# A change to a kernel

A Trainium2 kernel in Tile. Each change is traced through the code before it is run; then its result is given, and at the end why.

## The inputs

From the reference program:

~~~python
kernel_name = 'mk_macaron_d1_jaxref_r8_2745a8'
_drawn_inputs = setup_inputs
def setup_inputs(seed: int=0):
    np.random.seed(seed)
    _w = jnp.asarray
    def _L0_attn_setup():
        import jax, jax.numpy as jnp
        import numpy as np
        import math
        HIDDEN = 256
        NUM_HEADS = 16
        HEAD_SIZE = HIDDEN // NUM_HEADS
        BATCH = 2
        SEQ = 256
        key = jax.random.key(seed)
        k_x, k_wq, k_bq, k_wo, k_bo = jax.random.split(key, 5)
        scale_in = 1.0 / math.sqrt(HIDDEN)
        return {'x': jax.random.normal(k_x, (BATCH, SEQ, HIDDEN), dtype=jnp.float32), 'Wqkv': jax.random.normal(k_wq, (HIDDEN, 3 * HIDDEN), dtype=jnp.float32) * scale_in, 'bqkv': jax.random.normal(k_bq, (3 * HIDDEN,), dtype=jnp.float32) * 0.01, 'Wo': jax.random.normal(k_wo, (HIDDEN, HIDDEN), dtype=jnp.float32) * scale_in, 'bo': jax.random.normal(k_bo, (HIDDEN,), dtype=jnp.float32) * 0.01}
    _L0_attn_in = _L0_attn_setup()
    def _L0_ffn_setup():
        import jax, jax.numpy as jnp
        import numpy as np
        HIDDEN = 256
        N_EXPERTS = 8
        N_SHARED = 2
        TOP_K = 2
        MOE_FF = 176
        SHARED_FF = N_SHARED * MOE_FF
        SCALE = 2.5
        BATCH, SEQ = (2, 128)
        key = jax.random.key(seed)
        ks = jax.random.split(key, 8)
        s = 0.02
        return {'hidden_states': jax.random.normal(ks[0], (BATCH, SEQ, HIDDEN), jnp.float32), 'gate_w': jax.random.normal(ks[1], (N_EXPERTS, HIDDEN), jnp.float32) * s, 'shared_wg': jax.random.normal(ks[2], (SHARED_FF, HIDDEN), jnp.float32) * s, 'shared_wu': jax.random.normal(ks[3], (SHARED_FF, HIDDEN), jnp.float32) * s, 'shared_wd': jax.random.normal(ks[4], (HIDDEN, SHARED_FF), jnp.float32) * s, 'exp_wg': jax.random.normal(ks[5], (N_EXPERTS, MOE_FF, HIDDEN), jnp.float32) * s, 'exp_wu': jax.random.normal(ks[6], (N_EXPERTS, MOE_FF, HIDDEN), jnp.float32) * s, 'exp_wd': jax.random.normal(ks[7], (N_EXPERTS, HIDDEN, MOE_FF), jnp.float32) * s}
    _L0_ffn_in = _L0_ffn_setup()
    _d = {'L0_attn_x': _L0_attn_in['x'], 'L0_attn_Wqkv': _L0_attn_in['Wqkv'], 'L0_attn_bqkv': _L0_attn_in['bqkv'], 'L0_attn_Wo': _L0_attn_in['Wo'], 'L0_attn_bo': _L0_attn_in['bo'], 'L0_ffn_gate_w': _L0_ffn_in['gate_w'], 'L0_ffn_shared_wg': _L0_ffn_in['shared_wg'], 'L0_ffn_shared_wu': _L0_ffn_in['shared_wu'], 'L0_ffn_shared_wd': _L0_ffn_in['shared_wd'], 'L0_ffn_exp_wg': _L0_ffn_in['exp_wg'], 'L0_ffn_exp_wu': _L0_ffn_in['exp_wu'], 'L0_ffn_exp_wd': _L0_ffn_in['exp_wd']}
    _x0 = _d['L0_attn_x']
    _d['L0_attn_x'] = jax.random.normal(jax.random.fold_in(jax.random.key(seed), 1), (4, 512, 256), dtype=_x0.dtype)
    del _x0
    return _d
def setup_inputs(seed=0):
    import zlib
    import numpy as np
    out = dict(_drawn_inputs(seed))
    spreads = {}
    factors = {'L0_attn_bqkv': 4.878,
     'L0_attn_bo': 5.872,
     'L0_ffn_gate_w': 8.569,
     'L0_ffn_shared_wg': 2.893,
     'L0_ffn_shared_wu': 2.862,
     'L0_ffn_shared_wd': 2.857,
     'L0_ffn_exp_wg': 2.721,
     'L0_ffn_exp_wu': 2.692,
     'L0_ffn_exp_wd': 2.679}
    for name, (base, spread) in spreads.items():
        noise = np.random.default_rng([zlib.crc32(name.encode()), seed]).standard_normal(out[name].shape)
        drawn = base * np.exp(spread * noise) if base else spread * noise
        out[name] = jnp.asarray(drawn.astype(out[name].dtype))
    for name, factor in factors.items():
        out[name] = (out[name] * factor).astype(out[name].dtype)
    return out
~~~

## The kernel

This version passes the check below. Parts that the changes do not touch are left out, as marked.

~~~python
from contextlib import ExitStack
import concourse.bass as bass
import concourse.tile as tile
from concourse import mybir
from concourse.masks import make_causal_mask, make_identity, make_lower_triangular
from concourse._compat import with_exitstack
F32 = mybir.dt.float32
I32 = mybir.dt.int32
U32 = mybir.dt.uint32
PE = mybir.EngineType.PE
SP = mybir.EngineType.SP
AF = mybir.ActivationFunctionType
ALU = mybir.AluOpType
AX = mybir.AxisListType
PSUM = bass.MemoryType.PSUM
DRAM = bass.MemoryType.DRAM
P = 128
B = 4
S = 512
D = 256
NT = S // P
# ... lines 22 to 26 left out
E = 8
FE = 176
FS = 352
NC = 3
G2 = 2 * FE
FR = FE - P
HP = P // 2
T = B * S
# ... lines 35 to 43 stand in the diff
MASKED = -10000.0
DROP = -1e30
BIG = 3e38
def rows_of(c):
    return min(P, FS - c * P)
@with_exitstack
def macaron(ctx: ExitStack, tc: tile.TileContext, x_in, wqkv_in, bqkv_in, wo_in, bo_in, gate_in,
            swg_in, swu_in, swd_in, egu_in, ewd_in, out):
    nc = tc.nc
    const = ctx.enter_context(tc.tile_pool(name="const", bufs=1))
    work = ctx.enter_context(tc.tile_pool(name="work", bufs=2))
    dram = ctx.enter_context(tc.tile_pool(name="dram", bufs=1, space=DRAM))
    ps = ctx.enter_context(tc.tile_pool(name="ps", bufs=2, space=PSUM))
    ctx.enter_context(tc.manual_schedule())
    def bank(name, tag, bufs=3):
        return ps.tile([P, S], F32, tag=tag, name=name, bufs=bufs)
    def dense(name):
        return bank(name, "dense", 2)
    xs = [const.tile([P, NT, D], F32, name=f"x{b}") for b in range(B)]
    def load_x(b, eng):
        eng.dma_start(out=xs[b], in_=x_in[b].rearrange("(n p) d -> p n d", p=P))
    gw = const.tile([P, KD, E], F32, name="gw")
    wsg = const.tile([P, KD, FS], F32, name="wsg")
    wsu = const.tile([P, KD, FS], F32, name="wsu")
    wsd = const.tile([P, NC, D], F32, name="wsd")
    wgu = const.tile([P, KD, E * G2], F32, name="wgu")
    wd = const.tile([P, 2, E * D], F32, name="wd")
    wqkv = const.tile([P, KD, 3 * D], F32, name="wqkv")
    wo = const.tile([P, KD, D], F32, name="wo")
    bv = const.tile([P, KD], F32, name="bv")
    bo = const.tile([P, D], F32, name="bo")
    bqk = const.tile([P, 2, NH], F32, name="bqk")
# ... lines 76 to 95 left out
    ident = const.tile([P, P], F32, name="ident")
    make_identity(nc, ident)
    power = const.tile([P, NT], F32, name="power")
    nc.vector.memset(power, -0.5)
    desc = const.tile([P, E], F32, name="desc")
    for e in range(E):
        nc.vector.memset(desc[:, e:e + 1], float(E - e))
    triangle = const.tile([P, S], F32, name="triangle")
    nc.gpsimd.memset(triangle, 0.0)
    make_causal_mask(nc, triangle[:, S - P:S], mask_val=DROP)
    later = const.tile([P, P], F32, name="later")
    make_lower_triangular(nc, later, val=1.0, diag=False)
    onward = const.tile([P, P], F32, name="onward")
    nc.gpsimd.tensor_copy(onward, later)
    nc.gpsimd.memset(onward[0:1, :], 1.0)
    ones = const.tile([P, P], F32, name="ones")
    nc.gpsimd.memset(ones, 1.0)
    nfloor = const.tile([P, NT], F32, name="nfloor")
    nc.gpsimd.memset(nfloor, -MASKED)
    nc.gpsimd.affine_select(
        out=nfloor, in_=nfloor, compare_op=ALU.not_equal, fill=BIG,
        base=-(S - 1), pattern=[[P, NT]], channel_multiplier=1,
    )
    def numbers(pool, name, pattern, base=0, channel=0):
        t = pool.tile([P] + [n for _, n in pattern], F32, name=name)
        nc.gpsimd.iota(t, pattern=pattern, base=base, channel_multiplier=channel,
                       allow_small_or_imprecise_dtypes=True)
        return t
# ... lines 124 to 129 stand in the diff
    nc.gpsimd.memset(blank, 0.0)
    nc.gpsimd.iota(blank[:, D:D + 1], pattern=[[0, 1]], base=T, channel_multiplier=1,
                   allow_small_or_imprecise_dtypes=True)
    nc.gpsimd.memset(blank[:, D + 1:D + 2], -1.0)
    ticked = const.tile([1, 1], F32, name="ticked")
# ... lines 135 to 141 stand in the diff
    spread = [const.tile([P, NT, 4, 32], F32, name=f"spread{v}") for v in range(2)]
    own = const.tile([P, 2], F32, name="own")
    extra = const.tile([P, 2], F32, name="extra")
    qscale = const.tile([P, 2], F32, name="qscale")
    qbias = const.tile([P, 2, NH], F32, name="qbias")
    kbias = const.tile([P, 2, NH], F32, name="kbias")
    def blanks():
# ... lines 149 to 152 left out
    def constants():
        spare = work.tile([P, S], F32, tag="h", name="spare", bufs=NC + 1)
        pb = dense("pb")[:, 0:D]
        for k in range(KD):
            wide = spare[:, k * P:(k + 1) * P]
            nc.vector.tensor_scalar(wide, ones, bv[:, k:k + 1], None, ALU.mult)
            nc.tensor.matmul(pb, lhsT=wide, rhs=wo[:, k, :], start=(k == 0), stop=(k == KD - 1))
        nc.vector.tensor_tensor(bo, bo, pb, ALU.add)
        blocks = ident.rearrange("p (r c) -> p r c", c=32)
        for v in range(2):
            nc.vector.tensor_reduce(own[:, v:v + 1], blocks[:, :, 16 * v:16 * v + 16], AX.XY, ALU.add)
            at0 = 16 * (1 - v)
            nc.vector.tensor_reduce(extra[:, v:v + 1], blocks[:, :, at0:at0 + 1], AX.XY, ALU.add)
        nc.vector.tensor_scalar(qscale, extra, -0.25, 0.25, ALU.mult, ALU.add)
        for v in range(2):
            nc.vector.tensor_scalar(qbias[:, v], bqk[:, 0], qscale[:, v:v + 1], None, ALU.mult)
            nc.vector.tensor_scalar(
                kbias[:, v], bqk[:, 1], own[:, v:v + 1], extra[:, v:v + 1], ALU.mult, ALU.add
            )
    stats, roots, shifts, normed = {}, {}, {}, {}
    def measure(b, tiles=range(NT)):
        if tiles[0] == 0:
            stats[b] = work.tile([P, NT, 2], F32, tag="mv", name="mv", bufs=4)
        for t in tiles:
            st = work.tile([P, 6], F32, tag="st", name="st", bufs=4)
            nc.vector.bn_stats(st, xs[b][:, t, :])
            nc.vector.bn_aggr(stats[b][:, t, :], st)
    def root(b):
        rs = work.tile([P, NT], F32, tag="rs", name="rs", bufs=4)
        nc.gpsimd.tensor_scalar(rs, stats[b][:, :, 1], EPS, None, ALU.add)
        nc.gpsimd.tensor_tensor(rs, rs, power, ALU.pow)
        roots[b] = rs
    def offset(b):
        shift = work.tile([P, NT], F32, tag="nmr", name="nmr", bufs=4)
        nc.vector.scalar_tensor_tensor(shift, stats[b][:, :, 0], -1.0, roots[b], ALU.mult, ALU.mult)
        shifts[b] = shift
    def scale(b, tiles=range(NT), pool=None):
        if tiles[0] == 0:
            normed[b] = (pool or work).tile([P, NT, W], F32, tag="xn", name="xn", bufs=4 if pool else 2)
        for t in tiles:
            nc.scalar.activation(
                normed[b][:, t, 0:D], xs[b][:, t, :], AF.Identity,
                bias=shifts[b][:, t:t + 1], scale=roots[b][:, t:t + 1],
            )
    def transposed(src, k, dst):
        pt = dense("pt")
        for t in range(NT):
# ... lines 200 to 207 stand in the diff
        tc.add_to_no_dep_group(group, ins)
        members.append(ins)
    def tick():
        nc.gpsimd.memset(ticked, 0.0)
    def after(ins, others):
        for o in others:
            tc.add_manual_dep(ins, o.name, SYNC, reason="rows written through indices")
    def small(tag, shape=(P, NT, E), pool=None):
        if pool:
            return pool.tile(list(shape), F32, tag=f"{tag}w", name=tag)
        return work.tile(list(shape), F32, tag=tag, name=tag)
    def over(v, n):
        return v.unsqueeze(2).to_broadcast([P, n, E])
    def logits(bs, b, half):
        if b == bs[0] and half == 0:
            pl = dense("pl")[:, 0:len(bs) * NT * E]
            tops[bs] = {"pl": pl.rearrange("p (t e) -> p t e", e=E)}
        pl = tops[bs]["pl"]
        for t in (2 * half, 2 * half + 1):
            for k in range(KD):
                nc.tensor.matmul(
                    pl[:, bs.index(b) * NT + t, :],
# ... lines 230 to 232 left out
    def sigmoid(bs, i, pool=None):
        r = tops[bs]
        if i == 0:
            r["sc"] = small("r_sc", (P, len(bs) * NT, E), pool)
            nc.vector.tensor_scalar(r["sc"], r["pl"], -80.0, None, ALU.max)
            nc.scalar.activation(r["sc"], r["sc"], AF.Exp, scale=-1.0)
        else:
            nc.vector.tensor_scalar(r["sc"], r["sc"], 1.0, None, ALU.add)
            nc.vector.reciprocal(r["sc"], r["sc"])
    def top(bs, n, pool=None):
        r, nt = tops[bs], len(bs) * NT
        if n == 0:
            r["best"] = small("r_best", (P, 2, nt), pool)
            r["hot"] = small("r_hot", (P, 2, nt, E), pool)
            src = r["sc"]
        else:
            src = small("r_rest", (P, nt, E), pool)
            nc.vector.scalar_tensor_tensor(src, r["hot"][:, 0], -4.0, r["sc"], ALU.mult, ALU.add)
        m = r["best"][:, n]
        nc.vector.tensor_reduce(m, src, AX.X, ALU.max)
        eq = small("r_eq", (P, nt, E), pool)
        nc.vector.tensor_tensor(eq, src, over(m, nt), ALU.is_equal)
        nc.vector.tensor_tensor(eq, eq, desc.unsqueeze(1).to_broadcast([P, nt, E]), ALU.mult)
        km = r[n] = small(f"r_km{n}", (P, nt), pool)
        nc.vector.tensor_reduce(km, eq, AX.X, ALU.max)
        nc.vector.tensor_tensor(r["hot"][:, n], eq, over(km, nt), ALU.is_equal)
        if n == 1:
            r["both"] = small("r_both", (P, nt, E), pool)
            nc.vector.tensor_tensor(r["both"], r["hot"][:, 0], r["hot"][:, 1], ALU.add)
            for i, b in enumerate(bs):
                own = slice(i * NT, (i + 1) * NT)
                tops[b] = {
                    "best": r["best"][:, :, own], "hot": r["hot"][:, :, own],
# ... lines 266 to 278 stand in the diff
        nc.gpsimd.memset(xn[:, :, D + 2:W], 0.0)
        nc.gpsimd.tensor_copy(xn[:, :, D], token[:, NT * b:NT * (b + 1)])
# ... lines 281 to 287 stand in the diff
        nc.tensor.matmul(pp, lhsT=later, rhs=both.rearrange("p t e -> p (t e)"), start=True, stop=False)
        nc.tensor.matmul(pp, lhsT=ones, rhs=cum.rearrange("p t e -> p (t e)"), start=False, stop=True)
        row = small("r_row")
        nc.vector.tensor_tensor(row, pp.rearrange("p (t e) -> p t e", e=E), first_row, ALU.add)
        sel = small("r_sel", (P, 2, NT, E))
        nc.vector.tensor_tensor(sel, r["hot"], row.unsqueeze(1).to_broadcast([P, 2, NT, E]), ALU.mult)
        dest = small("r_dest", (P, 2, NT))
        nc.vector.tensor_reduce(dest, sel, AX.X, ALU.add)
        at = r["at"] = work.tile([P, 2, NT], U32, tag="r_at", name="r_at")
        nc.vector.tensor_copy(at, dest)
    def gate(group, b):
        best = tops[b]["best"]
        den = small("r_den", (P, NT))
        nc.vector.scalar_tensor_tensor(den, best[:, 0], 1e-20, best[:, 1], ALU.add, ALU.add)
        rec = small("r_rec", (P, NT))
        nc.vector.reciprocal(rec, den)
        g = work.tile([P, 2, NT], F32, tag="gate", name="gate", bufs=B + 1)
        nc.vector.scalar_tensor_tensor(
            g, best, 0.5 * SCALE, rec.unsqueeze(1).to_broadcast([P, 2, NT]), ALU.mult, ALU.mult
        )
        gates[group, b] = g
    def send(group, b, i):
        t, n = i // 2, i % 2
        at = tops[b]["at"]
        tick()
        apart(f"moved{group}", moves[group], nc.gpsimd.indirect_dma_start(
            out=dispatched[group][:], out_offset=bass.IndirectOffsetOnAxis(ap=at[:, n, t:t + 1], axis=0),
            in_=normed[b][:, t, :], in_offset=None,
        ).ins)
    def value(ap, engine, top):
        return nc.values_load(
# ... lines 319 to 354 stand in the diff
        past = small("past", (P, nb, E))
# ... lines 356 to 366 stand in the diff
        gu_i = small("gu", (P, nb), I32, True)
        nc.vector.tensor_scalar(gu_i, ex, E - 1.0, float(G2), ALU.min, ALU.mult)
        d_i = small("d", (P, nb), I32, True)
# ... lines 370 to 378 stand in the diff
        for hb in hbs:
            nc.vector.memset(hb[:, 1], 0.0)
        def load(p):
            g, js = pairs[p]
# ... lines 383 to 390 stand in the diff
                o = value(tables[g][2][0:1, js[1]:js[1] + 1], SP, (E - 1) * D)
                nc.sync.dma_start(out=wr[HP:HP + FR], in_=ewd_in[P:FE, bass.ds(o, D)])
        def turn_rows(p):
            g, js = pairs[p]
            xb, n, j = xbs.pop(p), len(js), js[0]
            pt = bank("xt", "b").rearrange("p (i k q) -> p i k q", i=2, k=KD)
            for i in range(n):
                for k in range(KD):
                    nc.tensor.transpose(pt[:, i, k], xb[:, i, k * P:(k + 1) * P], ident)
            xT = fp.tile([P, 2, KD, P], F32, tag="xT", name="xT", bufs=2)
            nc.scalar.copy(xT[:, 0:n], pt[:, 0:n])
            xTs[p] = xT
            second = fp.tile([P, 2], F32, tag="second", name="second", bufs=3)
            nc.vector.tensor_tensor(
                second[:, 0:n], xb[:, 0:n, D + 1], tables[g][3][:, j:j + n], ALU.not_equal
            )
            to = fp.tile([P, 2], U32, tag="to", name="to", bufs=6)
            nc.vector.scalar_tensor_tensor(
                to[:, 0:n], second[:, 0:n], float(T), xb[:, 0:n, D], ALU.mult, ALU.add
            )
            ids[p] = to
        def gate_up(p):
            g, js = pairs[p]
            xT, n = xTs.pop(p), len(js)
            a = fp.tile([P, 2, FE], F32, tag="ab", name="ab", bufs=2)
            hb = hbs[p % 2]
            gus = []
            for i, j in enumerate(js):
                gu = bank("gu", "a")
                gus.append(gu)
                o = value(tables[g][1][0:1, j:j + 1], PE, (E - 1) * G2)
                for k in range(KD):
                    nc.tensor.matmul(
                        gu[:, 0:G2], lhsT=xT[:, i, k], rhs=wgu[:, k, bass.ds(o, G2)],
# ... lines 425 to 428 left out
            for i, gu in enumerate(gus):
                for c, lo, hi in ((2 * i, 0, P), (1, P, FE)):
                    at = i * HP if c == 1 else 0
                    nc.vector.tensor_tensor(
                        hb[:, c, at:at + hi - lo], a[:, i, lo:hi], gu[:, FE + lo:FE + hi], ALU.mult
                    )
        def turn_hidden(p):
            hb, n = hbs[p % 2], len(pairs[p][1])
# ... lines 437 to 439 left out
            hT = fp.tile([P, 3, P], F32, tag="hT", name="hT", bufs=2)
            nc.vector.tensor_copy(hT[:, 0:n + 1], pt[:, 0:n + 1])
            hTs[p] = hT
        def down(p):
            g, js = pairs[p]
            hT, n, to = hTs.pop(p), len(js), ids.pop(p)
            pys = [bank("yb", "b")[:, 0:D] for _ in js]
            os = [value(tables[g][2][0:1, j:j + 1], PE, (E - 1) * D) for j in js]
            for i, o in enumerate(os):
                nc.tensor.matmul(pys[i], lhsT=hT[:, 2 * i], rhs=wd[:, 0, bass.ds(o, D)], start=True, stop=False)
            rests = [wd[0:FR, 1, bass.ds(os[0], D)]]
            if n > 1:
                rests.append(wrs.pop(p)[HP:HP + FR])
            for i, rest in enumerate(rests):
                r = slice(i * HP, i * HP + FR)
                nc.tensor.matmul(pys[i], lhsT=hT[r, 1], rhs=rest, start=False, stop=True)
            y = fp.tile([P, 2, D], F32, tag="yb", name="yb", bufs=3)
# ... lines 457 to 464 stand in the diff
        for p in range(AHEAD):
            load(p)
        for s in range(N + 3):
            if s + AHEAD < N:
                load(s + AHEAD)
            for f, p in ((turn_rows, s), (gate_up, s - 1), (turn_hidden, s - 2), (down, s - 3)):
                if 0 <= p < N:
                    f(p)
            for f, *args in beside.get(s, ()):
                f(*args)
    fetched = {}
    def fetch(group, b, pool=None, both=False, parts=((0, 1), (2, 3))):
        ys = fetched[group, b] = (pool or work).tile(
            [P, 2, NT, D], F32, tag="ys", name="ys", bufs=B if pool else 1
        )
        for ts in parts:
            for n in range(2):
                lo, size = n * T + b * S + ts[0] * P, len(ts) * P
                ins = (nc.scalar if both and n else nc.sync).dma_start(
                    out=ys[:, n, ts[0]:ts[-1] + 1],
                    in_=returned[group][lo:lo + size, :].rearrange("(t p) d -> p t d", p=P),
                ).ins
                after(ins, backs[group])
    def merge(group, b, t):
        for n in range(2):
            nc.vector.scalar_tensor_tensor(
                xs[b][:, t], fetched[group, b][:, n, t], gates[group, b][:, n, t:t + 1], xs[b][:, t],
                ALU.mult, ALU.add,
            )
    def weighted(group, b, i):
        t, n = i // 2, i % 2
        y = fetched[group, b][:, n, t]
        nc.scalar.mul(y, y, gates[group, b][:, n, t:t + 1])
    def joined(group, b, i):
        t, n = i // 2, i % 2
        nc.gpsimd.tensor_tensor(xs[b][:, t], xs[b][:, t], fetched[group, b][:, n, t], ALU.add)
    def store(b, q):
        nc.sync.dma_start(
            out=out[b, 2 * q * P:(2 * q + 2) * P, :].rearrange("(n p) d -> p n d", p=P),
            in_=xs[b][:, 2 * q:2 * q + 2],
        )
    hs, pending, waiting = {}, [], []
    UNITS = NC + 2
    def shared(b, i, silu, ring):
        xnT = rowsT[b]
        if i < NC:
            c, m = i, rows_of(i)
            gs = []
            def products(n):
                w = (wsg, wsu)[n]
                gs.append(bank("gs", "a"))
                for k in range(KD):
                    nc.tensor.matmul(
                        gs[-1][:m], lhsT=w[:, k, c * P:c * P + m], rhs=xnT[:, k, :],
                        start=(k == 0), stop=(k == KD - 1),
                    )
            def gated():
                h = hs[b, c] = work.tile([P, S], F32, tag="h", name="h", bufs=NC + 1)
                if silu:
                    nc.scalar.activation(h[:m], gs[0][:m], AF.Silu)
                else:
                    nc.scalar.activation(h[:m], gs[0][:m], AF.Tanh, scale=0.5)
                    nc.vector.scalar_tensor_tensor(h[:m], h[:m], 1.0, gs[0][:m], ALU.add, ALU.mult)
                nc.vector.scalar_tensor_tensor(
                    h[:m], h[:m], 1.0 if silu else 0.5, gs[1][:m], ALU.mult, ALU.mult
# ... lines 530 to 541 left out
        def added():
            xv = xs[b][:, 2 * q:2 * q + 2, :]
            nc.vector.scalar_tensor_tensor(xv, po, 0.5, xv, ALU.mult, ALU.add)
        return products, added
    def flush():
        while pending:
            pending.pop(0)()
    def fill(silu=True, lag=1, ring=False):
        flush()
# ... lines 551 to 554 left out
        if not lag:
            flush()
    opened = []
    def half_fill(silu=True, ring=False):
        if not opened:
            flush()
# ... lines 561 to 566 left out
    def wait_with(*bs):
        todo = [[(b, i) for i in range(UNITS)] for b in bs]
        waiting.extend(todo[0][:NC])
        for n, units in enumerate(todo):
            if n + 1 < len(todo):
                waiting.append(todo[n + 1][0])
            waiting.extend(units[NC:])
            if n + 1 < len(todo):
                waiting.extend(todo[n + 1][1:NC])
# ... lines 576 to 578 left out
    def attention(ap, beside):
# ... lines 580 to 582 left out
        def turn_in(b, k):
            if k == 0:
                xnTs[b] = work.tile([P, KD, S], F32, tag="xnT", name="xnT")
            transposed(normed[b], k, xnTs[b])
        def project(b, half, s, k):
            if k == 0:
                pqs[b] = dense("pq")
            pq, c0 = pqs[b], s * D + half * P
# ... lines 591 to 596 left out
            to = ap.tile([P, 2, S], F32, tag=name, name=name, bufs=3)
            for v in range(2):
                if s == 0:
                    bias, scale = qbias[:, v, half:half + 1], qscale[:, v:v + 1]
                else:
                    bias, scale = kbias[:, v, half:half + 1], own[:, v:v + 1]
                nc.scalar.activation(to[:, v], pq, AF.Identity, bias=bias, scale=scale)
            (qs, ks)[s][b, half] = to
# ... lines 605 to 618 left out
        def behind(b, t):
            bh = behinds[b, t] = ap.tile([P, H, 1 + HD], F32, tag="behind", name="behind", bufs=2)
            nc.gpsimd.tensor_copy(bh, va[:, t, :, 0:1 + HD])
        def bias(b, q):
            xv = xs[b][:, 2 * q:2 * q + 2]
            nc.gpsimd.tensor_tensor(xv, xv, bo.unsqueeze(1).to_broadcast([P, 2, D]), ALU.add)
        def rows(r):
            return slice(32 * r, 32 * r + 32)
        def max_pair(w, pair):
            b, g, t = w // 16, w // 4 % 4, TILES[w % 4]
            half, v, n = g // 2, g % 2, (t + 1) * P
            if w % 16 == 0 and pair == 0:
                mxs[b] = ap.tile([P, NT, H], F32, tag="mx", name="mx", bufs=2)
# ... lines 632 to 651 left out
        def shift(j):
# ... lines 653 to 657 left out
            nc.vector.tensor_tensor(q[:, g % 2], q[:, g % 2], pm, ALU.add)
        def exp_pair(w, pair):
            b, g, c = w // 16, w // 4 % 4, w % 4
            half, v, n = g // 2, g % 2, S - c * P
            if w not in prs:
                prs[w] = ap.tile([P, 4, n], F32, tag=f"pr{c}", name=f"pr{c}", bufs=2 if c < 1 else 1)
            pr = prs[w]
            for i in (2 * pair, 2 * pair + 1):
                sc = bank("se", "b")
                nc.tensor.matmul(
                    sc[:, :n], lhsT=ks[b, half][rows(i), v, c * P:(c + 1) * P],
                    rhs=qs[b, half][rows(i), v, c * P:S], start=True, stop=True,
# ... lines 670 to 672 left out
            nc.gpsimd.affine_select(
                out=dg, in_=dg, compare_op=ALU.is_ge, fill=0.0,
                base=0, pattern=[[0, 2], [1, P]], channel_multiplier=-1,
            )
        def weigh(j, c):
# ... lines 678 to 682 left out
            for r in range(4):
                nc.tensor.matmul(
                    av[rows(r), c * P:S], lhsT=va[:, c, 4 * g + r, :], rhs=pr[:, r],
                    start=(c == 0), stop=(c == NT - 1),
                )
            if c == NT - 1:
                if g == 0:
                    oTs[b] = ap.tile([P, NG, S], F32, tag="oT", name="oT")
                nc.scalar.copy(oTs[b][:, g, :], av)
        def masked_weight(b):
            we = ap.tile([P, NT, H], F32, tag="we", name="we", bufs=1)
            nc.vector.scalar_tensor_tensor(
                we, mxs[b], -1.0, nfloor.unsqueeze(2).to_broadcast([P, NT, H]), ALU.mult, ALU.min
            )
            nc.vector.tensor_scalar(we, we, -MASKED, MASKED, ALU.min, ALU.add)
# ... lines 698 to 700 left out
        def masked(b, t):
# ... lines 702 to 707 left out
            if t > 0:
                nc.vector.tensor_tensor(behinds[b, t - 1][0:1], pw[0:1], live[0:1], ALU.add)
            nc.vector.tensor_tensor(
                os[b][:, t], pw, wes[b][:, t].unsqueeze(2).to_broadcast([P, H, 1 + HD]), ALU.mult
            )
        def normalize(b, t):
            if t == 0:
                ats[b] = ap.tile([P, NT, D], F32, tag="at", name="at")
# ... lines 716 to 719 left out
            nc.vector.tensor_tensor(o, o, pa.rearrange("p (h d) -> p h d", d=32)[:, :, 0:1 + HD], ALU.add)
            rc = ap.tile([P, H], F32, tag="rc", name="rc", bufs=2)
            nc.vector.reciprocal(rc, o[:, :, 0])
            (nc.gpsimd if b < B - 1 else nc.vector).tensor_tensor(
                ats[b][:, t].rearrange("p (h d) -> p h d", d=HD), o[:, :, 1:1 + HD],
                rc.unsqueeze(2).to_broadcast([P, H, HD]), ALU.mult,
            )
        def turn(b, k):
            if k == 0:
                aTs[b] = work.tile([P, KD, S], F32, tag="fT", name="aT")
            transposed(ats[b], k, aTs[b])
        def output(b, i, n):
# ... lines 732 to 739 left out
            if n == 1:
                xv = xs[b][:, 2 * i:2 * i + 2]
                nc.vector.tensor_tensor(xv, xv, py, ALU.add)
        def at_round(s, f, *args):
            beside.setdefault(s, []).append((f, args))
        NW = 16 * B
        for j in range(4 * B - 1):
            for c in range(NT):
                at_round(PER * (j + 1) + c, weigh, j, c)
        for b in range(B):
# ... lines 750 to 765 left out
            if b < B - 2:
# ... lines 767 to 772 left out
            elif b < B - 1:
# ... lines 774 to 779 left out
        for j in range(4 * B):
            at_round(PER * j + PER - 1 - LEAD, spread_out, j)
            at_round(PER * j - 2, shift, j)
        def run(first, end):
            for s in range(first, end):
# ... lines 785 to 789 left out
                for f, args in beside.get(s, []):
                    f(*args)
        fetch(FIRST, 0)
        for _ in range(5):
            fill()
        for t in (0, 1):
            merge(FIRST, 0, t)
        for i in range(NT, 2 * NT):
            weighted(FIRST, 0, i)
            joined(FIRST, 0, i)
        measure(0)
        root(0)
        fill()
        offset(0)
        scale(0)
        flush()
        for k in range(KD):
            turn_in(0, k)
        fill(ring=True)
        for half in range(2):
            for s in range(2):
                if (half, s) != (1, 1):
                    for k in range(KD):
                        project(0, half, s, k)
        flush()
# ... lines 815 to 817 left out
            for n in range(2):
                at_round(-8 + 2 * i + n, values, 0, i, n)
        for s in (-4, -3):
            at_round(s, half_fill)
        run(-LEAD, 2 * NW)
        b, j = B - 1, 4 * B - 1
# ... lines 824 to 832 stand in the diff
            normalize(b, t)
        fill()
        for k in range(KD):
            turn(b, k)
        fill(lag=0)
        for n in range(2):
            output(b, 0, n)
        measure(b, (0, 1))
        fill()
# ... lines 842 to 845 left out
    def turn_out(b, k, pool=None, tag="fT"):
        if k == 0:
            rowsT[b] = (pool or work).tile([P, KD, S], F32, tag=tag, name="fT", bufs=2)
        transposed(normed[b], k, rowsT[b])
    def start(fp):
        def turned(b):
            for k in range(KD):
                turn_out(b, k, fp if b < 2 else None)
        def scored(bs):
            for b in bs:
                for half in range(2):
                    logits(bs, b, half)
        def choose(bs, pool=None):
            sigmoid(bs, 1, pool)
            for n in range(2):
                top(bs, n, pool)
            for b in bs:
                count(FIRST, b)
        def scatter(b):
            rank(FIRST, b)
            label(b)
            for i in range(2 * NT):
                send(FIRST, b, i)
            gate(FIRST, b)
        def units(n):
            for _ in range(n):
                fill()
        wait_with(*range(B))
# ... lines 874 to 877 left out
        scale(0, pool=fp)
# ... lines 879 to 882 left out
        scale(1, pool=fp)
# ... lines 884 to 888 left out
        sigmoid((0,), 0)
# ... lines 890 to 892 left out
        for b in (2, 3):
            scale(b, pool=fp)
# ... lines 895 to 898 left out
        sigmoid((1,), 0)
# ... lines 900 to 902 left out
        scored((2, 3))
        scatter(1)
        sigmoid((2, 3), 0, fp)
        units(1)
        choose((2, 3), fp)
        units(2)
# ... lines 909 to 915 stand in the diff
        flush()
    kept = dram.tile([P, KD, S], F32, name="kept")
    def keep(b):
        nc.sync.dma_start(out=kept, in_=rowsT[b])
    def fetch_kept(b):
        rowsT[b] = work.tile([P, KD, S], F32, tag="xnT", name="kT")
# ... lines 922 to 928 stand in the diff
    for b in range(1, B):
        r0 = 8 * NT * b
        at_round(r0 - 44 if b > 1 else -LEAD, fetch, FIRST, b)
        for i in range(2 * NT):
            at_round(r0 - 39 + i, weighted, FIRST, b, i)
            at_round(r0 - 38 + i, joined, FIRST, b, i)
# ... lines 935 to 940 left out
    for b in range(B - 2):
        r0 = 8 * NT * b
# ... lines 943 to 945 left out
        at_round(r0 + 61, offset, b)
        for i in range(2):
            at_round(r0 + 62 + i, scale, b, (2 * i, 2 * i + 1))
            at_round(r0 + 68 + i, turn_out, b, i)
            at_round(r0 + 71, logits, (b,), b, i)
        at_round(r0 + 72, sigmoid, (b,), 0)
# ... lines 952 to 963 stand in the diff
    at_round(r0 + 51, root, b)
    at_round(r0 + 52, offset, b)
    for i in range(2):
        at_round(r0 + 53 + i, scale, b, (2 * i, 2 * i + 1))
# ... lines 968 to 979 stand in the diff
    at_round(102, keep, 1)
    at_round(113, fetch_kept, 1)
# ... lines 982 to 987 stand in the diff
        attention(ap, beside)
    with tc.tile_pool(name="experts2", bufs=1) as fp:
        b = B - 1
        steps = {}
        def at_step(s, f, *args):
# ... lines 993 to 1037 stand in the diff
    from concourse.bass_utils import run_bass_kernel_spmd
    a = {k.split("_", 1)[1]: np.asarray(v) for k, v in inputs.items()}
    heads = np.arange(D).reshape(NH, 4, 2, HD).transpose(0, 2, 1, 3).reshape(D)
    cols = np.concatenate([np.arange(2 * D), 2 * D + heads])
    given = {
        "x": a["attn_x"],
        "wqkv": a["attn_Wqkv"][:, cols],
# ... lines 1045 to 1047 left out
        "gate": a["ffn_gate_w"].T,
        "swg": a["ffn_shared_wg"].T,
        "swu": a["ffn_shared_wu"].T,
        "swd": a["ffn_shared_wd"].T,
        "egu": np.concatenate([a["ffn_exp_wg"], a["ffn_exp_wu"]], axis=1).reshape(E * G2, D).T,
# ... lines 1053 to 1056 left out
    for name, v in given.items():
        v = np.ascontiguousarray(v)
        arrays[f"in_{name}"] = v
        args.append(nc.dram_tensor(f"in_{name}", v.shape, mybir.dt.from_np(v.dtype), kind="ExternalInput").ap())
    args.append(nc.dram_tensor("out", (B, S, D), F32, kind="ExternalOutput").ap())
# ... lines 1062 to 1065 left out
~~~

## The check

Each version is built for the chip and then run in the instruction-level simulator with its race detector on. The run must end, and the outputs must be finite and agree with the reference within bounds. A version can fail by a data race, a semaphore race, a deadlock, NaN or inf, wrong values, a read of memory that it has not written, or a refusal by the build. The simulator fills memory that was never written with NaN and refuses most reads of bytes that still belong to an earlier tile. Tile gives a tile its slot at its first write; tiles of one tag take their slots in the order in which the code first writes them, while other ready work may be reordered; a deadlock over slots is found when the kernel is built. The race detector takes semaphore waits and drains, with what follows from them, as order. Queue order serves between TensorE's matmuls and transposes, except in the row-tile case below; on another engine it does not order a compute instruction's write after an earlier compute instruction's read, whatever the distance. It also counts as data races, when nothing orders them, two engines on one PSUM bank and 32-partition quadrant, reads included; two matmuls from different row tiles of one tiling mode into one bank and quadrant; and two Pool instructions in which different Q7 cores both read or both write the same 16 partitions, the cores being counted from each operand's start partition. A wait on an engine's compute instruction covers its earlier compute instructions. Most reads of SBUF or PSUM bytes last written under another tensor's name are refused, padding included.

## Change 1, to the kernel above

~~~diff
--- before.py
+++ after.py
@@ -35,9 +35,12 @@
 W = D + 16
 ROWS = T + P
 PADROW = E * ROWS
-GROUPS = [range(B), range(B - 1), range(B - 1, B)]
-FIRST, MOST, LAST = range(3)
-NBS = [len(bs) * S * 2 // P + E - 1 for bs in GROUPS]
+ALL = T * 2 // P + E - 1
+EARLY = ((B - 1) * S * 2 - E * (P - 1) + P - 1) // P
+FIRST, LAST = range(2)
+NBS = [ALL, EARLY, ALL - EARLY]
+WHOLE, SOON, REST = range(3)
+LAYER = [FIRST, LAST, LAST]
 NB = max(NBS)
 EPS = 1e-5
 SCALE = 2.5
@@ -124,6 +127,8 @@
     token = numbers(const, "token", [[P, B * NT]], channel=1)
     first_row = numbers(const, "first_row", [[0, NT], [ROWS, E]])
     filled = numbers(const, "filled", [[P, T // P]])
+    taken = const.tile([P, 2 * E + 1], F32, name="taken")
+    nc.gpsimd.memset(taken[:, E:E + 1], 0.0)
     block = numbers(const, "block", [[1, NB]])
     block_row = numbers(const, "block_row", [[P, NB]])
     blank = const.tile([P, W], F32, name="blank")
@@ -135,7 +140,7 @@
     warm = const.tile([P, 1], F32, name="warm")
     nc.scalar.activation(warm, ones[:, 0:1], AF.Exp)
     dispatched, returned = {}, {}
-    for g in range(len(GROUPS)):
+    for g in (FIRST, LAST):
         dispatched[g] = dram.tile([PADROW + P, W], F32, name=f"dispatched{g}")
         returned[g] = dram.tile([2 * T, D], F32, name=f"returned{g}")
     va = const.tile([P, NT, H, 32], F32, name="va")
@@ -200,8 +205,8 @@
             nc.tensor.transpose(pt[:, t * P:(t + 1) * P], src[:, t, k * P:(k + 1) * P], ident)
         nc.scalar.copy(dst[:, k, :], pt)
     rowsT, counts, gates, tops = {}, {}, {}, {}
-    moves = [[] for _ in GROUPS]
-    backs = [[] for _ in GROUPS]
+    moves = [[], []]
+    backs = [[], []]
     SYNC = mybir.DependencyInfo(mybir.DependencyClass.Sync, mybir.DependencyReason.DATA)
     def apart(group, members, ins):
         tc.declare_no_dep(ins, group=group, reason="distinct rows")
@@ -266,13 +271,12 @@
                     "both": r["both"][:, own], "first": r[0][:, own],
                 }
     def count(group, b):
-        bs = GROUPS[group]
-        if b == bs[0]:
-            counts[group] = const.tile([P, len(bs) * NT + 1, E], F32, name=f"counts{group}")
+        if b == 0:
+            counts[group] = const.tile([P, B * NT + 1, E], F32, name=f"counts{group}")
             nc.vector.memset(counts[group][:, 0], 0.0)
         cum = counts[group]
         for t in range(NT):
-            n = (b - bs[0]) * NT + t
+            n = b * NT + t
             nc.vector.tensor_tensor(cum[:, n + 1], cum[:, n], tops[b]["both"][:, t], ALU.add)
     def label(b):
         xn = normed[b]
@@ -281,7 +285,7 @@
         nc.gpsimd.tensor_copy(xn[:, :, D + 1], tops[b]["first"])
     def rank(group, b):
         r = tops[b]
-        n = (b - GROUPS[group][0]) * NT
+        n = b * NT
         cum = counts[group][:, n:n + NT]
         pp = dense("pp")[:, 0:NT * E]
         both = r["both"]
@@ -319,36 +323,44 @@
             ap, engines=[engine], min_val=0, max_val=top,
             skip_runtime_bounds_check_because="the table is made from counts that add up to the tokens",
         )
-    tables = {}
-    def plan(group, pool=None):
-        nb, tiles = NBS[group], len(GROUPS[group]) * NT
+    tables, arrived = {}, []
+    def plan(run, pool=None):
+        group, nb = LAYER[run], NBS[run]
+        tiles = (B - 1 if run == SOON else B) * NT
         spare, used = None if pool else work.tile([P, S], F32, tag="h", name="spare", bufs=NC + 1), [0]
         def small(name, shape, dt=F32, keep=False):
             if pool or keep:
-                return (pool or work).tile(list(shape), dt, tag=f"p_{name}{group}", name=f"p_{name}", bufs=1)
+                return (pool or work).tile(list(shape), dt, tag=f"p_{name}{run}", name=f"p_{name}", bufs=1)
             n = shape[1] * (shape[2] if len(shape) > 2 else 1)
             lo, used[0] = used[0], used[0] + n
             t = spare[:, lo:lo + n]
             return t.rearrange("p (a b) -> p a b", b=shape[2]) if len(shape) > 2 else t
         total = dense("total")[:, 0:E]
         nc.tensor.matmul(total, lhsT=ones, rhs=counts[group][:, tiles], start=True, stop=True)
-        apart(f"moved{group}", moves[group], nc.sync.dma_start(
-            out=dispatched[group][PADROW:PADROW + P, :], in_=blank
-        ).ins)
-        pads = small("pads", (P, E), I32, True)
-        nc.vector.tensor_tensor(pads, total, first_row[:, 0], ALU.add)
-        for e in range(E):
-            r = value(pads[0:1, e:e + 1], SP, PADROW - P)
+        more = small("more", (P, E, tiles))
+        totals = total.unsqueeze(2).to_broadcast([P, E, tiles])
+        if run != SOON:
             apart(f"moved{group}", moves[group], nc.sync.dma_start(
-                out=dispatched[group][bass.ds(r, P), :], in_=blank
+                out=dispatched[group][PADROW:PADROW + P, :], in_=blank
             ).ins)
-        more = small("more", (P, E, tiles))
-        nc.vector.tensor_tensor(
-            more, total.unsqueeze(2).to_broadcast([P, E, tiles]),
-            filled[:, 0:tiles].unsqueeze(1).to_broadcast([P, E, tiles]), ALU.is_gt,
-        )
+            pads = small("pads", (P, E), I32, True)
+            nc.vector.tensor_tensor(pads, total, first_row[:, 0], ALU.add)
+            for e in range(E):
+                r = value(pads[0:1, e:e + 1], SP, PADROW - P)
+                apart(f"moved{group}", moves[group], nc.sync.dma_start(
+                    out=dispatched[group][bass.ds(r, P), :], in_=blank
+                ).ins)
+            nc.vector.tensor_tensor(
+                more, totals, filled[:, 0:tiles].unsqueeze(1).to_broadcast([P, E, tiles]), ALU.is_gt
+            )
+        else:
+            nc.vector.tensor_tensor(
+                more, totals, filled[:, 1:tiles + 1].unsqueeze(1).to_broadcast([P, E, tiles]), ALU.is_ge
+            )
         need = small("need", (P, E))
         nc.vector.tensor_reduce(need, more, AX.X, ALU.add)
+        if run == REST:
+            nc.vector.tensor_tensor(need, need, taken[:, 0:E], ALU.subtract)
         end = small("end", (P, E))
         nc.vector.tensor_tensor_scan(end, ones[:, 0:E], need, 0.0, ALU.mult, ALU.add)
         ends = end.unsqueeze(1).to_broadcast([P, nb, E])
@@ -356,11 +368,23 @@
         nc.vector.tensor_tensor(past, block[:, 0:nb].unsqueeze(2).to_broadcast([P, nb, E]), ends, ALU.is_ge)
         ex = small("ex", (P, nb))
         nc.vector.tensor_reduce(ex, past, AX.X, ALU.add)
+        st = small("st", (P, nb))
+        if run == REST:
+            change = small("change", (P, nb, E))
+            nc.vector.tensor_tensor(
+                change, past, taken[:, E + 1:].unsqueeze(1).to_broadcast([P, nb, E]), ALU.mult
+            )
+            skipped = small("skipped", (P, nb))
+            nc.vector.tensor_reduce(skipped, change, AX.X, ALU.add)
         nc.vector.tensor_tensor(past, past, ends, ALU.mult)
-        st = small("st", (P, nb))
         nc.vector.tensor_reduce(st, past, AX.X, ALU.max)
-        row = small("row", (P, nb))
-        nc.vector.scalar_tensor_tensor(row, st, -float(P), block_row[:, 0:nb], ALU.mult, ALU.add)
+        if run == REST:
+            nc.vector.scalar_tensor_tensor(st, skipped, taken[:, 0:1], st, ALU.add, ALU.subtract)
+            row = small("row", (P, nb))
+            nc.vector.scalar_tensor_tensor(row, st, float(P), block_row[:, 0:nb], ALU.mult, ALU.add)
+        else:
+            row = small("row", (P, nb))
+            nc.vector.scalar_tensor_tensor(row, st, -float(P), block_row[:, 0:nb], ALU.mult, ALU.add)
         nc.vector.scalar_tensor_tensor(row, ex, float(ROWS), row, ALU.mult, ALU.add)
         rows_i = small("rows", (P, nb), I32, True)
         nc.vector.tensor_scalar(rows_i, row, float(PADROW), None, ALU.min)
@@ -370,9 +394,14 @@
         nc.vector.tensor_scalar(d_i, ex, E - 1.0, float(D), ALU.min, ALU.mult)
         number = small("number", (P, nb), keep=True)
         nc.vector.tensor_scalar(number, ex, -1.0, float(E), ALU.mult, ALU.add)
-        tables[group] = rows_i, gu_i, d_i, number
-    def experts(fp, groups, beside):
-        pairs = [(g, list(range(j, min(j + 2, NBS[g])))) for g in groups for j in range(0, NBS[g], 2)]
+        tables[run] = rows_i, gu_i, d_i, number
+        if run == SOON:
+            nc.vector.tensor_scalar(end, end, float(nb), None, ALU.min)
+            nc.vector.tensor_copy(taken[:, 0:1], end[:, 0:1])
+            nc.vector.tensor_tensor(taken[:, 1:E], end[:, 1:E], end[:, 0:E - 1], ALU.subtract)
+            nc.vector.tensor_tensor(taken[:, E + 1:], taken[:, 1:E + 1], taken[:, 0:E], ALU.subtract)
+    def experts(fp, runs, beside):
+        pairs = [(r, list(range(j, min(j + 2, NBS[r])))) for r in runs for j in range(0, NBS[r], 2)]
         AHEAD = 3
         xbs, wrs, ids, xTs, hTs = {}, {}, {}, {}, {}
         hbs = [fp.tile([P, 3, P], F32, name=f"hb{i}") for i in range(2)]
@@ -383,8 +412,10 @@
             xb = fp.tile([P, 2, W], F32, tag="xb", name="xb", bufs=5)
             for i, j in enumerate(js):
                 r = value(tables[g][0][0:1, j:j + 1], SP, PADROW)
-                ins = nc.sync.dma_start(out=xb[:, i], in_=dispatched[g][bass.ds(r, P), :]).ins
-                after(ins, moves[g])
+                ins = nc.sync.dma_start(out=xb[:, i], in_=dispatched[LAYER[g]][bass.ds(r, P), :]).ins
+                if g == SOON:
+                    apart(f"moved{LAST}", [], ins)
+                after(ins, arrived if g == SOON else moves[LAYER[g]])
             xbs[p] = xb
             if len(js) > 1:
                 wr = wrs[p] = fp.tile([P, D], F32, tag="wr", name="wr", bufs=AHEAD + 4)
@@ -457,8 +488,9 @@
             for i in range(n):
                 (nc.vector.tensor_copy if i else nc.scalar.copy)(y[:, i], pys[i])
                 tick()
-                apart(f"back{g}", backs[g], nc.gpsimd.indirect_dma_start(
-                    out=returned[g][:], out_offset=bass.IndirectOffsetOnAxis(ap=to[:, i:i + 1], axis=0),
+                layer = LAYER[g]
+                apart(f"back{layer}", backs[layer], nc.gpsimd.indirect_dma_start(
+                    out=returned[layer][:], out_offset=bass.IndirectOffsetOnAxis(ap=to[:, i:i + 1], axis=0),
                     in_=y[:, i], in_offset=None, bounds_check=2 * T - 1, oob_is_err=False,
                 ).ins)
         N = len(pairs)
@@ -824,9 +856,9 @@
         for c in range(NT):
             weigh(j, c)
         for i in range(2, 2 * NT):
-            send(MOST, b - 1, i)
-        plan(MOST)
-        gate(MOST, b - 1)
+            send(LAST, b - 1, i)
+        arrived.extend(moves[LAST])
+        gate(LAST, b - 1)
         fill()
         fill()
         for t in range(NT):
@@ -909,7 +941,7 @@
         for b in (2, 3):
             scatter(b)
         units(1)
-        plan(FIRST, fp)
+        plan(WHOLE, fp)
         units(2)
         constants()
         units(6)
@@ -922,7 +954,7 @@
         nc.sync.dma_start(out=rowsT[b], in_=kept)
     with tc.tile_pool(name="experts0", bufs=1) as fp:
         start(fp)
-        experts(fp, [FIRST], {})
+        experts(fp, [WHOLE], {})
     beside = {}
     def at_round(s, f, *args):
         beside.setdefault(s, []).append((f, args))
@@ -952,12 +984,12 @@
         at_round(r0 + 73, sigmoid, (b,), 1)
         at_round(r0 + 74, top, (b,), 0)
         at_round(r0 + 75, top, (b,), 1)
-        at_round(r0 + 76, count, MOST, b)
+        at_round(r0 + 76, count, LAST, b)
         at_round(r0 + 76, label, b)
-        at_round(r0 + 77, rank, MOST, b)
+        at_round(r0 + 77, rank, LAST, b)
         for i in range(2 * NT):
-            at_round(r0 + 78 + i, send, MOST, b, i)
-        at_round(r0 + 86, gate, MOST, b)
+            at_round(r0 + 78 + i, send, LAST, b, i)
+        at_round(r0 + 86, gate, LAST, b)
     b, r0 = B - 2, 8 * NT * (B - 2)
     for t in range(NT):
         at_round(r0 + 47 + t, measure, b, (t,))
@@ -968,12 +1000,12 @@
         at_round(r0 + 55, turn_out, b, i)
         at_round(r0 + 57, logits, (b,), b, i)
         at_round(r0 + 58 + i, sigmoid, (b,), i)
-        at_round(r0 + 62 + i, send, MOST, b, i)
+        at_round(r0 + 62 + i, send, LAST, b, i)
     for n in range(2):
         at_round(r0 + 59 + n, top, (b,), n)
-    at_round(r0 + 60, count, MOST, b)
+    at_round(r0 + 60, count, LAST, b)
     at_round(r0 + 60, label, b)
-    at_round(r0 + 61, rank, MOST, b)
+    at_round(r0 + 61, rank, LAST, b)
     at_round(70, wait_with, 0)
     for s in (73, 78, 81, 86, 93):
         at_round(s, fill, False, 0)
@@ -982,6 +1014,7 @@
     at_round(117, wait_with, 1)
     for s in (118, 119, 120, 121, 122, 123, 125, 127):
         at_round(s, half_fill, False, True)
+    at_round(127, plan, SOON)
     at_round(127, wait_with, 2)
     at_round(127, wait_with, 3)
     with tc.tile_pool(name="attention", bufs=1) as ap:
@@ -993,45 +1026,40 @@
             steps.setdefault(s, []).append((f, *args))
         at_step(0, offset, b)
         at_step(0, scale, b)
-        at_step(0, fill)
-        at_step(1, flush)
+        at_step(0, fill, True, 0)
         for k in range(KD):
-            at_step(2, turn_out, b, k, None, "xnT")
+            at_step(1, turn_out, b, k, None, "xnT")
         for half in range(2):
-            at_step(3, logits, (b,), b, half)
-        at_step(4, sigmoid, (b,), 0)
-        at_step(5, sigmoid, (b,), 1)
+            at_step(2, logits, (b,), b, half)
+        at_step(2, sigmoid, (b,), 0)
+        at_step(3, sigmoid, (b,), 1)
         for n in range(2):
-            at_step(5 + n, top, (b,), n)
-        at_step(6, count, LAST, b)
-        at_step(6, label, b)
-        at_step(7, rank, LAST, b)
+            at_step(3, top, (b,), n)
+        at_step(3, count, LAST, b)
+        at_step(3, label, b)
+        at_step(3, fill, True, 0)
+        at_step(3, rank, LAST, b)
+        at_step(4, plan, REST, fp)
         for i in range(2 * NT):
-            at_step(8 + i // 2, send, LAST, b, i)
-        at_step(8, gate, LAST, b)
-        at_step(9, plan, LAST, fp)
-        n = (NBS[MOST] + 1) // 2 + (NBS[LAST] + 1) // 2
-        for at in (10, 11, 12):
+            at_step(4 + i // NT, send, LAST, b, i)
+        at_step(4, gate, LAST, b)
+        for at in (5, 7):
             at_step(at, fill, True, 0)
+        n = (NBS[SOON] + 1) // 2 + (NBS[REST] + 1) // 2
         for f in (fill, fill, flush):
             at_step(n + 2, f)
-        n = (NBS[MOST] + 1) // 2 + 2
-        for c in range(B - 1):
-            at_step(n + c, fetch, MOST, c, fp)
-            for t in range(NT):
-                at_step(n + 2 + 2 * c + t // 2, merge, MOST, c, t)
-                if t % 2:
-                    at_step(n + 2 + 2 * c + t // 2, store, c, t // 2)
-        experts(fp, [MOST, LAST], steps)
-        fetch(LAST, b, fp, True, ((0,), (3,), (1,), (2,)))
-        for i in (2 * NT - 2, 2 * NT - 1):
-            weighted(LAST, b, i)
-            joined(LAST, b, i)
-        merge(LAST, b, 0)
-        merge(LAST, b, 1)
-        store(b, 0)
-        merge(LAST, b, 2)
-        store(b, 1)
+        experts(fp, [SOON, REST], steps)
+        for b in range(B):
+            fetch(LAST, b, fp, True, ((0, 1), (2, 3)) if b < B - 1 else ((0,), (3,), (1,), (2,)))
+        for b in range(B):
+            for i in (2 * NT - 2, 2 * NT - 1):
+                weighted(LAST, b, i)
+                joined(LAST, b, i)
+            merge(LAST, b, 0)
+            merge(LAST, b, 1)
+            store(b, 0)
+            merge(LAST, b, 2)
+            store(b, 1)
 def kernel(**inputs):
     import numpy as np
     import concourse.bacc as bacc
~~~

### Trace

1. Hunks in order.
- Constants: GROUPS goes; ALL, EARLY, NBS by run (WHOLE, SOON, REST), LAYER maps a run to a layer.
- New const `taken` [P,17], column 8 memset to 0.
- Two dispatched/returned pairs in place of three; `moves` and `backs` shortened.
- `count`/`rank` index by `b * NT`; counts tile [P,17,8] for each layer.
- `plan(run)`: SOON has no pads and counts full blocks; REST subtracts `taken`; new `change`, `skipped`; `arrived`.
- `load`: SOON reads join the no-dep group `moved1` and wait on `arrived`.
- `down`: scatter into `returned[LAYER[g]]`.
- The attention tail records `arrived`; `plan(SOON)` moves to round 127.
- experts2: earlier steps, and all fetch/merge/store after the experts.

2. Block counts. ALL = 4096/128+7 = 39. EARLY = (3072-1016+127)//128 = 2183//128 = 17. Could three batches give fewer than 17 full blocks? The sum of floors is at least (3072-8*127)/128 = 16.06, so 17 always exist. Total need is at most 39, so REST needs at most 22, which is NBS[REST]. `block` has NB = 39 columns.

3. SOON table. `filled[:, 1:13]` holds 128..1536 of 16 columns; `is_ge` counts floor(n/128). One expert gets at most one row per token, so at most 1536 rows: 12 comparisons suffice. `counts[LAST][:, 12]` is written by `count` for b=2 at round 64+60 = 124, before round 127. `count` for b=0 memsets column 0 first.

4. Is `taken` right? `end` is clipped to 17 after `past` has used it. Column 0 is end0, columns 1..7 are differences, column 8 is the memset 0, and columns 9..16 are taken[e+1]-taken[e], 8 wide. Input and output slices do not overlap. Every column REST reads is written under the name `taken`.

5. REST row. `skipped` sums the changes for e below ex, giving taken[ex]-taken[0]. The next line gives (skipped + taken[0]) - start. Row = 128*(taken[ex]-start+j) + ex*ROWS. First trip, j=0, ex=0: row 128*taken[0], the first block not yet used. For ex=8, taken[8]=0 and j>=end[7], so row >= 8*ROWS = PADROW, clipped by `min`. The order `skipped`, then `past*ends`, then `st` is kept, so `past` is not overwritten too soon.

6. Spare in SOON: more 96, need 8, end 8, past 136, ex, st and row 17 each: 299 of 512 floats. The kept tables use `p_rows1` and the like with bufs=1, written once. REST in fp adds `change` of 704 bytes and `skipped` of 88, against fewer DRAM tiles and a counts total of 34 columns against 35 before. Growth is small.

7. Does `spare` at round 127 steal an "h" slot? Tag h has 4 slots. From round 118 come eight half fills, the last at 127, listed ahead of the plan; then weigh, sends and `fill()`. None of the printed lines between the new position and the old one takes an h tile, so the first-write order is unchanged. `total` likewise comes before the same fills; which bank the pending unit holds is in omitted lines. `total` itself has one reader, `more`, issued at once, and `total` is the matmul's only new operand.

8. Do SOON reads see bytes unwritten? Ranks grow from tile to tile, so rows below 128*floor(n) come from batches 0..2. Sends 0 and 1 of b=2 go at 126 and 127, the other six after the run, then `arrived.extend(moves[LAST])` copies 24 sends. Each SOON load has a Sync dependency on all of them. The row is W wide, with columns D..W filled by `label`. The missing pads are not needed for full blocks.

9. Race against batch 3? Putting SOON loads in `moved1` removes tracking against batch-3 sends and the pad writes. Those sends land at ranks no lower than n_e of the first three batches, and pads at the final totals; SOON rows end below n_e. PADROW is not touched by SOON, whose 17 blocks all have ex<8. The addresses are disjoint, as with the already unordered sends. The group might also drop order over `xb` slots: slot p+5 is freed by `turn_rows(p)`, a non-member that waits on load p, so the chain remains.

10. REST ordering. SOON has 9 pairs, REST 11, N=20. Load p=9 is issued at s=6, ahead of step 6's list. `plan(REST)` runs in step 4 and sends in 4 and 5 (4 + i//4). So tables exist and `moves[LAST]` holds all 32 sends and 9 pad writes when `after` is called. REST loads are outside the group, so tracking also applies. Partial blocks read pad rows; pad columns give index 2T+p, dropped by `bounds_check`.

11. SP blocking: pad registers at step 4 wait for `pads` on VectorE, which waits for the `total` matmul. PE work before it needs loads up to s=4; loads up to p=7 are already issued. No cycle.

12. Steps and fills. Step 0 scale, 1 turn_out, 2 logits and sigmoid 0, 3 sigmoid 1, top, count, label, fill, rank. Each producer precedes its consumer. Fills: steps 0, 3, 5, 7 and two at 22, six in all; before, 0, 10, 11, 12 and two, also six. Round 22 exists since N+3 = 23. Does a fill need batch 3 before `rowsT[3]`? The printed tail has five fills of eleven units, assuming four units of batch 1 done; step 0 then takes (2,4) and step 3 takes (3,0), after step 1. Omitted lines may hold more, yet step 0 came before turn_out in the old order too.

13. Single pair at p=8: only `hT[0:FR,1]` is used for i=0, so stale upper rows of hb never enter.

14. `down` scatters: each (choice, token) row is written once across SOON and REST, in `returned[1]`. All fetches come after the experts and wait on `backs[LAST]`. Four `ys` tiles fit bufs=B=4. For each b, t=3 goes through `weighted` then `joined`, t=0,1,2 through merge, and each store follows its two tiles; Tile's tracking orders ScalarE, Pool, VectorE and the store. The shared units' `added` come by step 22.

15. New VectorE operands: all start at partition 0, with at most one PSUM tensor (`totals`) in each. The Trainium skill's PSUM page limits a VectorE instruction to one PSUM tensor input; this is kept. The `taken[:, 0:1]` scalar is fp32.

16. Weighing: no fault found. The riskiest access is the untracked SOON load of `dispatched[LAST]`, closed by `after(ins, arrived ...)` with the floor count. Residual risk lies in PSUM slots around round 127 and the omitted fill code. The forecast is a pass.

Verdict before the run: it passes the check (chance of passing: 82 in 100).

### Result

The version failed with a data race.

~~~text
RaceCondition: Single-core race (core 0)
READ(dispatched1_157) without proper synchronization with prior op WRITE(dispatched1_157) that updates DMASW0_49 to 176, but this READ only waited on DMASW0_49 >= 160. Both are SDMA packets (numbered per (queue, engine) ring, over the whole run, in the order their producers registered them): prior is packet #80 on SWDGE queue 0 (qPoolDynamic) engine 8; current is packets on HWDGE queue of SP (qSPDynamicHW) engines 0,1,2,3,4,5,6,7,8,9,10,11,12,13,14,15 (#100 on engine 0): different DMA queues, and nothing but a waited semaphore orders packets across queues. Remedy: wait the earlier DMA's semaph [cut]
Prior Instruction I-5181 :  PL DMACopy wait:S[DMASW0_49]>=160 out=[dt.float32@dispatched1_157_set:[[272, 17536], [1, 272]]] in=[dt.float32@xn_4722_set:[[1088, 128], [1, 272]], dt.uint32@r_at_5126_set+4:[[8, 128], [1, 1]], R[Pool_last_index_5179]] queue=qPoolDynamic mode=Copy oob_is_err=True cce_op=AluOpType.bypass single_packet=False ant_dge_precooked=False  update:S[DMASW0_49]+=16
Current Instruction I-5773 :  SP DMACopy wait:S[PE_49]>=1639 out=[dt.float32@xb_5769_set:[[544, 128], [1, 272]], R64[SP_bcreg0_lo:SP_bcreg0_hi]] in=[dt.float32@dispatched1_157_set:R[SP_tmp_10183][[272, 128], [1, 272]], R64[SP_bcreg0_lo:SP_bcreg0_hi]] queue=qSPDynamicHW mode=Copy oob_is_err=True cce_op=AluOpType.bypass single_packet=False ant_dge_precooked=True  update:S[DMAHW7_49]+=16
~~~

## Trying a fix

The current line is the SP read of `dispatched1` into `xb_5769`, likely the first SOON load. The prior is a send: `r_at_5126` at +4 is n=1, t=0, so i=1. Its count 176 is the eleventh on DMASW0; packet #80, counted from 0 after 32 FIRST sends, 39 WHOLE scatters and 8 sends of batch 0, is batch 1's. `arrived` holds it, and batch 2's later sends too, yet the read is covered only to 160. So the edges from `after` had no effect. The change set this off with `apart(f"moved{LAST}", [], ins)`: load and sends then share a group declared free of dependencies, which evidently covers manual edges. Step 8 took those edges as kept. The remark before the prior line is cut. The repair must take the loads out of the group. WHOLE and REST loads already stand outside it, and no other printed reader joins one.

~~~diff
--- before.py
+++ after.py
@@ -414,6 +414,4 @@
                 r = value(tables[g][0][0:1, j:j + 1], SP, PADROW)
                 ins = nc.sync.dma_start(out=xb[:, i], in_=dispatched[LAYER[g]][bass.ds(r, P), :]).ins
-                if g == SOON:
-                    apart(f"moved{LAST}", [], ins)
                 after(ins, arrived if g == SOON else moves[LAYER[g]])
             xbs[p] = xb
~~~

Each SOON load now keeps its edges to all 24 sends, as REST loads do to theirs. Loads 0 to 7 precede batch 3's pads and sends in the code; load 8, at s=5, may also wait for writes of step 4. Those need only earlier PE work and loads already issued, so no cycle appears. Rows of batch 3 stay disjoint from full blocks. No space is added. The remaining risk is a hidden second fault, in the REST arithmetic or in PSUM. Chance of passing: 80 in 100.

The patched version passed the check.

The pass shows that taking the loads out of the group removes the fault; whether the manual edges or the tracked ones now give the wait is not shown. The patched version was not run on a chip. It cures the fault with more order than needed: load 8 may wait for step 4's sends and pads, and batch 3's sends and pads may wait for earlier SOON reads, part of the overlap sought. A separate group in `load`, `send` and `plan` for SOON loads and batch 3's writes would be another place. "Those need only earlier PE work and loads already issued" is false: the sends also need VectorE's `at` and Pool's `label`. Counting Pool's DMAs assumes none in left-out lines.

## Why change 1 failed

The Trainium skill's DMA page gives the rule: before a DMA that reads what an earlier DMA wrote, wait on the earlier DMA's completion semaphore; the same engine or queue does not order them. Before the change the loads had the same `after`, but stood in no group, so tracking protected them as well. Why the manual edges were lost inside the group is not printed. A chip may read rows that have not landed.

The trace in hindsight. Step 8 went wrong: "Each SOON load has a Sync dependency on all of them." It took the call in `after` for a wait, without testing it against the membership declared in the line just above. Step 9 then asked only about "batch-3 sends and the pad writes", though the group `moved1` holds every batch's sends; the printed `apart` with `tc.declare_no_dep` and the load's use of that group name showed it. The earlier kernel never showed that `after` suffices alone. Step 16 named the right access and closed it with the line that failed.

Step 6 also set "fewer DRAM tiles" against SBUF growth, which they do not offset.

To carry over. When a reader is added to a no-dependency group to free it from some writers, list every member: if a writer whose bytes it needs is in that group, do not count a manual edge as the wait.
